# A change to a kernel

A Trainium2 kernel in raw Bass for eight cores. Each change is traced through the code before it is run; then its result is given, and at the end why.

## The inputs

From the reference program:

~~~python
kernel_name = 'mk_conv_preact_d4_conv_nchw128_921e75'
~~~

The reference program's inputs, by name, type and shape, before any split over the cores:

~~~text
x: float32 [4, 128, 128, 128]
L0_conv_ln_w: float32 [128]
L0_conv_ln_b: float32 [128]
L0_conv_W_in: float32 [512, 128]
L0_conv_conv_w: float32 [256, 4]
L0_conv_conv_b: float32 [256]
L0_conv_W_xproj: float32 [40, 256]
L0_conv_W_dt: float32 [256, 8]
L0_conv_b_dt: float32 [256]
L0_conv_A_log: float32 [256, 16]
L0_conv_D: float32 [256]
L0_conv_W_out: float32 [128, 256]
L1_conv_w_kg: float32 [36, 32, 3, 3]
L1_conv_b_kg: float32 [36]
L1_conv_w_pw: float32 [128, 32, 1, 1]
L1_conv_b_pw: float32 [128]
L2_conv_weight: float32 [8, 128, 128, 3, 3]
L2_conv_bias_e: float32 [8, 128]
L2_conv_fc_w: float32 [8, 128]
L2_conv_fc_b: float32 [8]
L2_conv_se_w1: float32 [16, 128]
L2_conv_se_w2: float32 [128, 16]
L3_conv_weight: float32 [128, 128, 3, 3]
L3_conv_conv_bias: float32 [128]
L3_conv_bias: float32 [1]
~~~

## The kernel

This version passes the check below. Parts that the changes do not touch are left out, as marked.

~~~python
from contextlib import ExitStack
import numpy as np
import concourse.bass as bass
from concourse import mybir
from concourse.bass import ds
F32 = mybir.dt.float32
F32R = mybir.dt.float32r
ALU = mybir.AluOpType
ACT = mybir.ActivationFunctionType
CORES = 8
BATCH, C, H, W = 4, 128, 128, 128
ROWS = 4
T = ROWS * W
TILES = H // ROWS
SPLIT = CORES // BATCH
OWN = TILES // SPLIT
HALVES = 2
DS = 16
D_CONV = 4
QUADS = 4
STATES = 4
GROUPS = DS // STATES
UNITS = HALVES * GROUPS
NUNITS = UNITS * TILES
X_BUFS, DA_BANKS, ZS_BUFS, U_BUFS = 5, 3, 3, 2
B_ROW, C_ROW = 32, 48
TAPS = 9
PRODUCTS = (0, 3, 1, 2)
PAIRS = W // 2
# ... lines 30 to 40 stand in the diff
SILU = "silu_and_others"
AT = {
    "norm_in": -12, "variance": -11, "xn": -10, "xc1": -10, "xc0": -9, "silu": -8,
    "xdbl": -7, "dt": -6, "delta": -5, "du": -4, "rep0": -4, "rep1": -2,
    "b0": -4, "b1": -3, "b2": -2, "b3": -2, "c1": -2, "c3": 1,
    "skip0": -1, "skip1": 3, "gate0": 6, "gate1": 10, "project": 12, "stats": 15,
# ... lines 47 to 50 left out
def tile_at(w, stage):
    t, left = divmod(w - AT[stage], UNITS)
    return t if left == 0 and 0 <= t < TILES else None
# ... lines 54 to 66 left out
def shape_tables():
# ... lines 68 to 84 left out
    fw = np.zeros((W, MODES, 2))
# ... lines 86 to 98 left out
    tb = np.zeros((4, ROWS, 4, 2, ROWS, W))
    for j in range(4):
        for r in range(ROWS):
            for fy in range(4):
                ph = two_pi * (4 * j + fy) * w
                tb[j, r, fy, 0, r], tb[j, r, fy, 1, r] = np.cos(ph) / (H * W), -np.sin(ph) / (H * W)
    tb = tb.reshape(C, ROWS * PAIRS, 2)
    return {
# ... lines 107 to 109 left out
        "t_fw": fw.reshape(W, 32), "t_fh": fh.reshape(H, 64), "t_rot": rot.reshape(1, -1),
        "t_ta": ta.reshape(C, TILES * 32), "t_tb": np.stack([tb[:, :, 0], -tb[:, :, 1]], 1).reshape(C, T),
    }
def build(nc, io, out):
    ctx = ExitStack()
    with ctx:
        def sb(name, shape, dt=F32):
            return ctx.enter_context(nc.sbuf_tensor(name, shape, dt))
        def sem(name):
            return ctx.enter_context(nc.semaphore(name))
# ... lines 120 to 134 stand in the diff
        (ln_w, ln_b, eps_gn, b_kg, b_pw, b_e, b_l3, b_one) = (cols[:, k:k + 1] for k in range(8))
        x_bias, z_bias, conv_b, dt_b, d_skip = (cols[:, 8 + 2 * k:10 + 2 * k] for k in range(5))
# ... lines 137 to 143 stand in the diff
        stats = sb("stats", [C, TILES, 6])
        tile_sums = sb("tile_sums", [C, 2, TILES])
        def carve(tensor):
            at = [0]
            def take(n):
# ... lines 149 to 160 left out
        b_sb = [take(T) for _ in range(GROUPS)]
# ... lines 162 to 183 left out
        fw, fh, rot = take(2 * MODES), take(4 * MODES), take(4 * T)
        win = [take(6 * PADW).rearrange("p (r w) -> p r w", r=6) for _ in range(2)]
        out_buf = [take(T) for _ in range(2)]
        over = take(2 * T)
        gated = [over[:, T * k:T * (k + 1)] for k in range(2)]
        win.append(over[:, 0:6 * PADW].rearrange("p (r w) -> p r w", r=6))
        dft_flat = take(TILES * C)
        w_half = [dft_flat[:, 0:TAPS * C].rearrange("p (k o) -> p k o", k=TAPS), w2]
        w_mid = [v.rearrange("p (k o) -> p k o", k=6) for v in (
            dft_flat[:, TAPS * C:(TAPS + 6) * C], w_c.rearrange("p k c -> p (k c)")[:, 0:6 * C])]
# ... lines 194 to 197 left out
        dft_wt = dft_flat.rearrange("p (f c) -> p f c", f=2 * MODES)
        rot_tmp = gated[0]
        lower_half = take(1)
        mid2 = take(ROWS * PAIRS).rearrange("p (r j) -> p r j", r=ROWS)
# ... lines 202 to 204 left out
        w_hl = [sb(f"w_hl{k}", [C, 3 * len(PRODUCTS), C], F32R) for k in range(2)]
        tap_sel = w_hl[0][:, 0:TAPS, :]
        SIZE = len(PRODUCTS) * WIN_ROWS * PAIRS
        def transformed(flat):
            return flat.rearrange("p (c r j) -> p c r j", c=len(PRODUCTS), r=WIN_ROWS)
        v_parts = [sb(f"v_part{k}", [C, SIZE], F32R)[:, :] for k in range(2)]
        by_column = [v[:, 0:ROWS * PADW].rearrange("p (r w) -> p r w", r=ROWS) for v in v_parts]
# ... lines 212 to 230 stand in the diff
            gshift_ready g_ready cen_ready sq_ready var_ready lnv_ready rs_ready hist_done xn_ready
            xc_ready z_ready u_ready zs_ready xdbl_ready dts_ready dt_ready abs_done relu_done exp_done
            sp_ready delta_ready du_ready skip_done cbc_ready drive_ready da_ready
            scan_ready st_saved prod_ready pprod_ready sums_done gate_done proj_ready x0_upd
            selectors win1 bycol_ps byhigh_ready bylow_ready kern_ready kh_ready kl_ready bc_ready prod1_ready addp_done
# ... lines 236 to 242 stand in the diff
        x_first = [sem(f"x_first{k}") for k in range(8)]
        delta_in, du_in = ([sem(f"{n}_in{h}") for h in range(HALVES)] for n in ("delta", "du"))
        b_in, c_in = [sem(f"b_in{g}") for g in range(GROUPS)], {g: sem(f"c_in{g}") for g in c_sb}
        stored = [sem(f"stored{p}") for p in range(2)]
        def px(i, rows=ROWS, up=0):
            return xres[:, ds(W * (1 - up) + T * i, rows * W)]
        def tiles(tile, count=TILES):
            for i in range(count):
                tile(i, i % 2, min(i, 2), min(count - 1 - i, 2))
        loads = [
            (square[:, :], io["t_square"]), (w_in_raw, io["w_in"]), (conv_rows, io["conv_rows"].partition_broadcast(C)),
            (w_x[:, :, :], io["w_x"]), (w_dt[:, :, :], io["w_dt"]), (w_out[:, :, :], io["w_out"]),
# ... lines 255 to 266 left out
        LATE = 16 * len(late)
# ... lines 268 to 272 left out
        def _(sp):
            sp.sem_inc(S["x1_upd"], RING)
# ... lines 275 to 288 left out
            for w in steps():
                for g in range(GROUPS):
                    t = tile_at(w, f"b{g}")
                    if t is not None:
                        sp.wait_ge(S["dts_ready"], t + 1)
                        if t:
                            sp.wait_ge(S["drive_ready"], UNITS * (t - 1) + GROUPS + g + 1)
                        spread(b_sb[g], t, B_ROW + g, b_in[g])
                for g in c_sb:
                    t = tile_at(w, f"c{g}")
                    if t is not None:
                        sp.wait_ge(S["dts_ready"], t + 1)
                        if t:
                            sp.wait_ge(S["pprod_ready"], pooled(UNITS * (t - 1) + GROUPS + g + 1))
                        spread(c_sb[g], t, C_ROW + g, c_in[g])
                for h in range(HALVES):
                    t = tile_at(w, f"rep{h}")
                    if t is not None:
                        sp.wait_ge(S["delta_ready"], t + 1)
                        if t:
                            sp.wait_ge(S["da_ready"], QUADS * (UNITS * (t - 1) + GROUPS * (h + 1)))
                        replicate(t, h, delta, delta_rep, delta_in)
                        sp.wait_ge(S["du_ready"], t + 1)
                        if t:
                            sp.wait_ge(S["drive_ready"], UNITS * (t - 1) + GROUPS * (h + 1))
                        replicate(t, h, du, du_rep, du_in)
            sp.wait_ge(S["xc_ready"], HALVES * TILES)
            for dst, src in kernels:
                sp.dma_start(dst, src).then_inc(S["kernels_in"], 16)
            sp.wait_ge(S["x0_upd"], TILES)
            for dst, src in late:
                sp.dma_start(dst, src).then_inc(S["late_in"], 16)
            for i in range(TILES):
                sp.wait_ge(S["dftw_ready"], i + 1)
                sp.dma_start(dft_wt[ROWS * i:ROWS * (i + 1), :, :], dft_w[:, i, :]).then_inc(S["dftt_ready"], 16)
            def store(i, p, seen, left):
                sp.wait_ge(S["out_ready"], i + 1)
                sp.dma_start(out[:, T * i:T * (i + 1)], out_buf[p]).then_inc(stored[p], 16)
            tiles(store, OWN)
            for p in range(2):
                sp.wait_ge(stored[p], 16 * (OWN // 2))
        @block.tensor
        def _(pe):
            def mm(dst, lhs, rhs, start=True, stop=True):
                return pe.matmul(dst, lhs, rhs, start=start, stop=stop)
            pe.wait_ge(S["weights_in"], loaded)
            for k in range(4):
                last_mm = mm(bank[2][:, k:k + 1], w_in_raw[:, C * k:C * (k + 1)], ln_b)
            last_mm.then_inc(S["prep_pe"], 1)
            def group_norm(layer):
                s = layer + 1
# ... lines 340 to 346 stand in the diff
            def bcast_c(q):
                t, k = divmod(q, UNITS)
                pe.wait_ge(S["dts_ready"], t + 1)
                if vectored(q):
                    pe.wait_ge(S["prod_ready"], vectored(q))
                mm(c_ps[:, :], c_sel[:, k % GROUPS, :], dts[t % 2]).then_inc(S["cbc_ready"], 1)
            def skip(t, h):
# ... lines 354 to 356 left out
                mm(y_ps[h][:, :], w_skip[:, h, :], u[t % U_BUFS][:, h, :], stop=False).then_inc(S["skip_done"], 1)
            def sums(q):
                h, n = divmod(q % UNITS, GROUPS)
# ... lines 360 to 363 left out
                for d in range(QUADS):
                    m = mm(y_ps[h][32 * d:32 * (d + 1), :], sum_sel[:, :], chain[q % X_BUFS][:, d, :],
                           start=False, stop=(n == GROUPS - 1))
# ... lines 367 to 373 left out
            for w in steps():
                t = tile_at(w, "silu")
                if t is not None:
                    for n, h in enumerate((1, 0)):
                        pe.wait_ge(S["u_ready"], HALVES * t + n + 1)
                        mm(mid_ps[h][:, :], w_z[:, C * h:C * (h + 1)], xn[:, D_CONV - 1:]).then_inc(S["z_ready"], 1)
# ... lines 380 to 390 left out
                if t is not None:
                    pe.wait_ge(S["gate_done"], HALVES * (t + 1))
                    pe.wait_ge(S["delta_ready"], min(t + 3, TILES))
# ... lines 394 to 398 left out
                if t is not None:
# ... lines 400 to 402 left out
                    mm(mid_ps[0][:, :], center, g_tile).then_inc(S["cen_ready"], 1)
                t = tile_at(w, "variance")
                if t is not None:
# ... lines 406 to 408 left out
                    mm(mid_ps[1][:, :], meanmat, sq).then_inc(S["var_ready"], 1)
# ... lines 410 to 420 left out
                if t is not None:
                    pe.wait_ge(S["zs_ready"], HALVES * (t + 1))
                    pe.wait_ge(S["dts_ready"], t + 1)
                    for h in range(HALVES):
                        mm(mid_ps[h][:, :], w_dt[:, h, :], dts[t % 2]).then_inc(S["dt_ready"], 1)
# ... lines 426 to 441 left out
            def pointwise(t, p):
# ... lines 443 to 445 left out
                mm(bank[p][:, :], w_pw[:, :], prods[p][:, 0, :], start=False).then_inc(S["pw_ready"], 1)
# ... lines 447 to 460 left out
            def tile1(t, p, seen, left):
                for k in range(TAPS):
# ... lines 463 to 465 left out
                    mm(bank[4 + (TAPS * t + k) % BC_BANKS][:, :], tap_sel[:, k, :], hl[p][:, :]).then_inc(S["bc_ready"], 1)
# ... lines 467 to 474 left out
            tiles(tile1)
            for k in range(TAPS - BC_BANKS, TAPS):
                pointwise_tap(TILES - 1, 1, k)
            group_norm(2)
            pe.wait_ge(S["late_in"], LATE)
            pe.wait_ge(S["avg_ready"], 1)
            mm(work0[:, 0:1], se_w1, avg).then_inc(S["se1_ps"], 1)
            pe.wait_ge(S["se1_ready"], 1)
            mm(work1[:, 0:1], se_w2, se_mid).then_inc(S["se2_ps"], 1)
            def conv(t, p, layer, stop=True):
                pe.wait_ge(S[f"v_low{layer}"], t + 1)
                if t >= 2:
                    pe.wait_ge(S[f"conv{layer}_done"], 2 * (t - 1))
                for c in range(len(PRODUCTS)):
                    dst = conv_ps[layer][p][c // 2][:, ROWS * PAIRS * (c % 2):ROWS * PAIRS * (c % 2 + 1)]
                    for ky in range(3):
                        for w_part, x_part in ((0, 0), (0, 1), (1, 0)):
                            m = mm(dst.rearrange("p (r j) -> p r j", r=ROWS), w_hl[w_part][:, 3 * c + ky, :],
                                   v_hl[p][x_part][:, c, ky:ky + ROWS, :],
                                   start=(ky == 0 and w_part == x_part and (stop or c != 1)),
# ... lines 495 to 528 stand in the diff
                m = mm(work0[:, 32 * fy:32 * (fy + 1)], dft_wt[:, 2 * fy + 1, :], fh[:, 32:64], start=False)
            m.then_inc(S["spec_ps"], 1)
            pe.wait_ge(S["w_split"], 2)
            pe.wait_ge(S["dftw_ready"], TILES)
            conv(0, 0, 3, False)
            for k in range(TAPS):
                pe.wait_ge(S["xt_ready"], k + 1)
                if k == CONV_AT:
                    conv(1, 1, 3, False)
                for j in range(4):
                    m = mm(o_ps[j][:, 0:C], x_tap[:, k, C * j:C * (j + 1)], w3[:, k, :],
                           start=(k == 0), stop=(k == TAPS - 1))
            m.then_inc(S["o_ps"], 1)
            def low_rows(t, p):
                pe.wait_ge(S["ta_ready"], t + 1)
                for j in range(4):
                    m = mm(low_ps[p][32 * j:32 * (j + 1), 0:C], ta[p], o_t[:, j, :])
# ... lines 546 to 548 left out
            def tile3(t, p, seen, left):
                if seen == 2:
                    conv(t, p, 3, False)
                if left:
                    low_rows(t + 1, 1 - p)
                pe.wait_ge(S["low_ready"], t + 1)
                mm(conv_ps[3][p][0][:, :], low[p], tab_b, start=False).then_inc(S["conv3_ready"], 1)
            tiles(tile3, OWN)
        @block.scalar
        def _(act):
            act.wait_ge(S["prep_pool"], 1)
            for dst, src in loads:
                act.dma_start(dst, src).then_inc(S["weights_in"], 16)
            act.preload_act_table_set(LN_EXP)
            act.wait_ge(S["weights_in"], loaded)
            act.activation(a_neg[:, :], a_neg[:, :], ACT.Exp).then_inc(S["prep_act"], 1)
# ... lines 565 to 571 stand in the diff
            act.wait_ge(S["prep_dve"], D_CONV + 2)
            act.wait_ge(S["prep_pool"], 3)
            def save(q):
                k = q % UNITS
                act.wait_ge(S["scan_ready"], QUADS * (q + 1))
                act.activation(state[:, QUADS * k:QUADS * (k + 1)].unsqueeze(2),
                               chain[q % X_BUFS][:, :, T - 1:T], ACT.Copy).then_inc(S["st_saved"], 1)
            def decay(i):
                q, d = divmod(i, QUADS)
                t, k = divmod(q, UNITS)
                h = k // GROUPS
# ... lines 583 to 585 left out
                act.activation(da_ps[i % DA_BANKS][:, :], delta_rep[h][:, d, :], ACT.Exp,
                               scale=a_neg[:, QUADS * k + d:QUADS * k + d + 1]).then_inc(S["da_ready"], 1)
            def gates(t):
# ... lines 589 to 592 left out
                for n, h in enumerate((1, 0)):
                    act.wait_ge(S["xc_ready"], HALVES * t + n + 1)
                    first = D_CONV - 1 if t == 0 else 0
                    for c in range(first):
                        act.activation(u[t % U_BUFS][:, h, c:c + 1], mid_ps[h][:, c:c + 1], ACT.Silu,
                                       bias=u_bias[:, c, h:h + 1])
                    act.activation(u[t % U_BUFS][:, h, first:T], mid_ps[h][:, first:T], ACT.Silu,
                                   bias=u_bias[:, D_CONV - 1, h:h + 1]).then_inc(S["u_ready"], 1)
                if t >= ZS_BUFS:
                    act.wait_ge(S["proj_ready"], t - ZS_BUFS + 1)
                for n, h in enumerate((1, 0)):
                    act.wait_ge(S["z_ready"], HALVES * t + n + 1)
                    act.activation(zs[t % ZS_BUFS][:, h, :], mid_ps[h][:, :], ACT.Silu,
                                   bias=z_bias[:, h:h + 1]).then_inc(S["zs_ready"], 1)
                act.preload_act_table_set(LN_EXP)
            def after_decay(w, n):
                t = tile_at(w, "norm_in")
                if t is not None and n == 0:
                    act.wait_ge(S["gshift_ready"], 1)
                    if t:
                        act.wait_ge(S["xn_ready"], t)
                        act.wait_ge(S["z_ready"], HALVES * t)
                        act.activation(xn[:, 0:D_CONV - 1], xn[:, T:T + D_CONV - 1], ACT.Copy).then_inc(S["hist_done"], 1)
                        act.wait_ge(S["hist_done"], t)
                    act.activation(g_tile, px(t), ACT.Identity, scale=grstd, bias=gshift).then_inc(S["g_ready"], 1)
# ... lines 618 to 621 left out
                if t is not None and n == 1:
                    act.wait_ge(S["var_ready"], t + 1)
                    act.activation(rs, mid_ps[1][:, :], ACT.Ln, bias=eps_gn).then_inc(S["lnv_ready"], 1)
                if t is not None and n == 2:
                    act.wait_ge(S["lnv_ready"], t + 1)
                    act.activation(rs, rs, ACT.Exp, scale=-0.5).then_inc(S["rs_ready"], 1)
                t = tile_at(w, "xdbl")
                if t is not None and n == 1:
# ... lines 630 to 634 left out
                    act.activation(dts[t % 2], mid_ps[1][:, :], ACT.Copy).then_inc(S["dts_ready"], 1)
# ... lines 636 to 642 left out
                if t is not None and n < HALVES:
# ... lines 644 to 646 left out
                    act.activation(tmp[:, n, :], mid_ps[n][:, :], ACT.Abs, bias=dt_b[:, n:n + 1]).then_inc(S["abs_done"], 1)
                    act.wait_ge(S["abs_done"], HALVES * t + n + 1)
                    act.activation(mid_ps[n][:, :], mid_ps[n][:, :], ACT.Relu,
                                   bias=dt_b[:, n:n + 1]).then_inc(S["relu_done"], 1)
                if t is not None and n == 2:
                    act.wait_ge(S["abs_done"], HALVES * (t + 1))
                    act.activation(tmp, tmp, ACT.Exp, scale=-1.0).then_inc(S["exp_done"], 1)
                if t is not None and n == 3:
                    act.wait_ge(S["exp_done"], t + 1)
                    act.activation(tmp, tmp, ACT.Ln, bias=1.0).then_inc(S["sp_ready"], 1)
# ... lines 657 to 660 left out
            def keep_squares(t):
                act.wait_ge(S["x0_upd"], t + 1)
                act.wait_ge(S["neg_ready"], 1)
                act.wait_ge(S["xn_ready"], min(t + 4, TILES))
# ... lines 665 to 679 left out
            def high_columns(t):
                act.wait_ge(S["bycol_ps"], t + 1)
                act.activation(by_column[0][:, :, 1:W + 1], bank[2][:, :].rearrange("p (r w) -> p r w", r=ROWS),
                               ACT.Copy).then_inc(S["byhigh_ready"], 1)
            def high_kernels(t, p):
                act.wait_ge(S["kern_ready"], t + 1)
                act.activation(hl[p][:, :], bank[3][:, :], ACT.Identity, bias=b_kg).then_inc(S["kh_ready"], 1)
# ... lines 687 to 694 left out
            def window1(t):
                if t == 0:
                    act.wait_ge(S["gshift_ready"], 2)
# ... lines 698 to 705 left out
            def tile1(t, p, seen, left):
                if t + WINS1 - 1 < TILES:
                    window1(t + WINS1 - 1)
                if t == W2_AT:
                    act.wait_ge(S["late_in"], LATE)
                    act.activation(w_half[0], w2, ACT.Copy, scale=0.5).then_inc(S["w_halved"], 1)
# ... lines 712 to 721 left out
            act.wait_ge(S["bc_ready"], TAPS * TILES)
            round_weights(w_parts[0])
            group_norm(2)
            def window2(t, p):
                if t == 0:
                    act.wait_ge(S["gshift_ready"], 3)
# ... lines 728 to 732 left out
            act.activation(se_mid, work0[:, 0:1], ACT.Relu).then_inc(S["se1_ready"], 1)
            act.wait_ge(S["se2_ps"], 1)
            act.activation(se_exp, work1[:, 0:1], ACT.Exp, scale=-1.0).then_inc(S["seexp_ready"], 1)
            def high_products(t, p, layer):
                act.wait_ge(S[f"v_ready{layer}"], 3 * (t + 1))
                if t >= 2:
                    act.wait_ge(S[f"conv{layer}_ready"], t - 1)
                act.activation(v_hl[p][0], v_win[p], ACT.Copy).then_inc(S[f"v_high{layer}"], 1)
            def copy_m2(t, layer):
                act.wait_ge(S[f"conv{layer}_ready"], t + 1)
                if t:
                    act.wait_ge(S[f"mixed{layer}"], 2 * t)
# ... lines 745 to 781 stand in the diff
            for j in range(4):
                a = act.activation(o_t[:, j, :], o_ps[j][:, 0:C], ACT.Copy)
            a.then_inc(S["o_ready"], 1)
            def tile3(t, p, seen, left):
                act.wait_ge(S["low_ps"], t + 1)
                if seen == 2:
                    act.wait_ge(S["conv3_ready"], t - 1)
                act.activation(low[p], low_ps[p][:, 0:C], ACT.Copy).then_inc(S["low_ready"], 1)
                copy_m2(t, 3)
                if left == 2:
                    high_products(t + 2, p, 3)
            tiles(tile3, OWN)
        @block.gpsimd
        def _(pool):
            pool.memset(ones[:, :], 1.0)
            pool.memset(cols[:, :], 0.0)
            pool.memset(state[:, :], 0.0).then_inc(S["prep_pool"], 1)
            pool.wait_ge(S["weights_in"], loaded)
            for k in range(GROUPS):
                pool.tensor_copy(c_sel[:, k, :].rearrange("p (r j) -> p r j", j=STATES),
# ... lines 802 to 805 left out
            pool.tensor_tensor(w_c[:, :, :], conv_rows, w_in_raw[:, 0:2 * C].unsqueeze(1).broadcast_to(
                [C, D_CONV, HALVES * C]), ALU.mult).then_inc(S["prep_pool"], 1)
            pool.wait_ge(S["prep_pool"], 2)
            pool.tensor_scalar(w_c[:, :, :], w_c[:, :, :], ln_w, None, ALU.mult).then_inc(S["prep_pool"], 1)
            for w in steps():
                t = tile_at(w, "du")
                if t is not None:
                    pool.wait_ge(S["delta_ready"], t + 1)
                    pool.tensor_tensor(du, delta, u[t % U_BUFS], ALU.mult).then_inc(S["du_ready"], 1)
                q = unit(w + 2)
                if q is not None:
# ... lines 817 to 822 left out
                    pool.tensor_tensor(chain[q % X_BUFS], du_rep[h],
                                       b_sb[g].unsqueeze(1).broadcast_to([C, QUADS, T]),
                                       ALU.mult).then_inc(S["drive_ready"], 1)
                q = unit(w)
                if q is not None and on_pool(q):
# ... lines 828 to 832 left out
                    pool.tensor_tensor(x, x, c_sb[g].unsqueeze(1).broadcast_to([C, QUADS, T]),
                                       ALU.mult).then_inc(S["pprod_ready"], 1)
            def tile1(t, p, seen, left):
                pr = prods[p]
                for half in range(2):
                    pool.wait_ge(S["prod1_ready"], TAPS * t + 4 * (half + 1) + BC_BANKS)
                    lo = 4 * half
                    pool.tensor_tensor(pr[:, lo:lo + 2, :], pr[:, lo:lo + 2, :], pr[:, lo + 2:lo + 4, :],
                                       ALU.add).then_inc(S["addp_done"], 1)
                pool.wait_ge(S["addp_done"], 3 * t + 2)
                pool.tensor_tensor(pr[:, 0:2, :], pr[:, 0:2, :], pr[:, 4:6, :],
                                   ALU.add).then_inc(S["addp_done"], 1)
                pool.wait_ge(S["addp_done"], 3 * t + 3)
                pool.tensor_tensor(pr[:, 0, :], pr[:, 0, :], pr[:, 1, :], ALU.add).then_inc(S["sump_ready"], 1)
            tiles(tile1, TILES - 1)
            def transform(t, p, layer):
# ... lines 849 to 851 left out
                even, odd = (win[p][:, :, lo:lo + W].rearrange("p r (j c) -> p r j c", c=2)[:, :, :, 0] for lo in (2, 1))
                first, third = (win[p][:, :, lo:lo + W].rearrange("p r (j c) -> p c r j", c=2) for lo in (0, 2))
                pool.tensor_tensor(v_win[p][:, 0:2, :, :], first, third, ALU.subtract)
                pool.tensor_tensor(v_win[p][:, 2, :, :], odd, even, ALU.add)
                pool.tensor_tensor(v_win[p][:, 3, :, :], even, odd, ALU.subtract).then_inc(S[f"v_ready{layer}"], 3)
# ... lines 857 to 865 stand in the diff
            def phases(t, p):
                if t >= 2:
                    pool.wait_ge(S["low_ps"], t - 1)
                pool.tensor_tensor(ta[p], tab_a[:, ds(32 * t, 32)], ones[:, 0:1].broadcast_to([C, 32]),
                                   ALU.mult).then_inc(S["ta_ready"], 1)
            phases(0, 0)
            def tile3(t, p, seen, left):
                if left:
                    phases(t + 1, 1 - p)
                if left == 2:
                    transform(t + 2, p, 3)
            tiles(tile3, OWN)
        @block.vector
        def _(dve):
            def tile_stats(i):
                dve.bn_stats(stats[:, i, :], px(i)).then_inc(S["stats_done"], 1)
            def prepare():
# ... lines 883 to 890 left out
                for k in range(1, D_CONV):
                    dve.wait_ge(done, k)
                    dve.tensor_tensor(w_sum[:, k, :], w_sum[:, k - 1, :], conv_w[:, :, D_CONV - 1 - k],
                                      ALU.add).then_inc(done, 1)
                dve.wait_ge(done, D_CONV)
                dve.tensor_tensor(u_bias, w_sum, x_bias.unsqueeze(1).broadcast_to([C, D_CONV, HALVES]),
                                  ALU.mult).then_inc(done, 1)
# ... lines 898 to 900 left out
                dve.tensor_scalar(a_neg[:, :], a_neg[:, :], -1.0, None, ALU.mult).then_inc(done, 1)
# ... lines 902 to 910 left out
            def moments():
                done = S["totals_ready"]
                dve.tensor_reduce(totals, tile_sums[:, :, :], mybir.AxisListType.X, ALU.add).then_inc(done, 1)
                dve.wait_ge(done, 1)
                dve.tensor_scalar(mv, totals, 1.0 / (H * W), None, ALU.mult).then_inc(done, 1)
                dve.wait_ge(done, 2)
                dve.tensor_tensor(dmean, mv[:, 0:1], neg_mean, ALU.add).then_inc(done, 1)
                dve.wait_ge(done, 3)
                dve.tensor_scalar(neg_dmean, dmean, -1.0, None, ALU.mult).then_inc(done, 1)
                dve.wait_ge(done, 4)
                dve.scalar_tensor_tensor(out=mv[:, 1:2], in0=dmean, scalar=neg_dmean, in1=mv[:, 1:2], op0=ALU.mult,
                                         op1=ALU.add).then_inc(S["mv_ready"], 1)
            def group_norm(layer):
                s = layer + 1
                dve.wait_ge(S["stats_done"], TILES * s)
                dve.memset(spare, 0.0)
                if layer == 1:
                    moments()
                else:
                    dve.bn_aggr(mv, stats[:, :, :].rearrange("p t s -> p (t s)")).then_inc(S["mv_ready"], 1)
                dve.wait_ge(S["mv_ready"], s)
                dve.wait_ge(S["gmean_ps"], s)
                dve.tensor_copy(gmean, work0[:, 0:1]).then_inc(S["gmean_ready"], 1)
                dve.wait_ge(S["gmean_ready"], 2 * s - 1)
                dve.tensor_tensor(dmean, mv[:, 0:1], gmean, ALU.subtract).then_inc(S["gmean_ready"], 1)
                dve.wait_ge(S["gmean_ready"], 2 * s)
                dve.scalar_tensor_tensor(out=gvar, in0=dmean, scalar=dmean, in1=mv[:, 1:2], op0=ALU.mult,
                                         op1=ALU.add).then_inc(S["gvar_ready"], 1)
                dve.wait_ge(S["grstd_ready"], s)
                dve.scalar_tensor_tensor(out=gshift, in0=gmean, scalar=-1.0, in1=grstd, op0=ALU.mult,
                                         op1=ALU.mult).then_inc(S["gshift_ready"], 1)
            def normalise(dst, src):
                return dve.tensor_scalar(dst, src, gmean, grstd, ALU.subtract, ALU.mult)
            def window(i, p, counter):
                normalise(win[p][:, :, 1:W + 1],
                          px(i, 6, 1).rearrange("p (r w) -> p r w", r=6)).then_inc(S[counter], 1)
            def pad_rows():
                for r in (0, H + 1):
                    dve.tensor_scalar(xres[:, W * r:W * (r + 1)], ident, 0.0, gmean, ALU.mult,
                                      ALU.add).then_inc(S["pads_done"], 1)
                dve.wait_ge(S["pads_done"], WINS1 + 2)
            group_norm(0)
            dve.tensor_scalar(neg_mean, gmean, -1.0, None, ALU.mult).then_inc(S["neg_ready"], 1)
            done = S["prep_dve"]
            dve.wait_ge(S["prep_pe"], 1)
            def scan(q, d):
# ... lines 957 to 964 left out
                dve.tensor_tensor_scan(x, da_ps[i % DA_BANKS][:, :], x,
                                       state[:, QUADS * k + d:QUADS * k + d + 1],
                                       ALU.mult, ALU.add).then_inc(S["scan_ready"], 1)
            def read_out(q):
# ... lines 969 to 971 left out
                dve.tensor_tensor(x, x, c_ps[:, :].unsqueeze(1).broadcast_to([C, QUADS, T]),
                                  ALU.mult).then_inc(S["prod_ready"], 1)
            def after_scan(w, d):
                t = tile_at(w, "xn")
                if t is not None and d == 1:
                    dve.wait_ge(S["rs_ready"], t + 1)
                    dve.wait_ge(S["cen_ready"], t + 1)
                    dve.tensor_tensor(xn[:, D_CONV - 1:], mid_ps[0][:, :], rs, ALU.mult).then_inc(S["xn_ready"], 1)
# ... lines 980 to 994 left out
            for w in steps():
# ... lines 996 to 1000 left out
                for h in range(HALVES):
                    t = tile_at(w, f"gate{h}")
                    if t is not None:
                        dve.wait_ge(S["sums_done"], UNITS * t + GROUPS * (h + 1))
                        dve.wait_ge(S["zs_ready"], HALVES * (t + 1))
                        z = zs[t % ZS_BUFS][:, h, :]
                        dve.tensor_tensor(z, y_ps[h][:, :], z, ALU.mult).then_inc(S["gate_done"], 1)
            group_norm(1)
            for p in range(WINS1):
                dve.memset(win[p][:, :, 0:1], 0.0)
                dve.memset(win[p][:, :, W + 1:W + 2], 0.0).then_inc(S["pads_done"], 1)
# ... lines 1012 to 1021 left out
            def low_columns(t):
                dve.wait_ge(S["byhigh_ready"], t + 1)
                dve.tensor_tensor(by_column[1][:, :, 1:W + 1], bank[2][:, :].rearrange("p (r w) -> p r w", r=ROWS),
                                  by_column[0][:, :, 1:W + 1].bitcast(F32), ALU.subtract).then_inc(S["bylow_ready"], 1)
            def rest(t, p):
                dve.wait_ge(S["kh_ready"], t + 1)
                dve.scalar_tensor_tensor(out=hl[p][64:128, :], in0=bank[3][64:128, :],
                                         scalar=b_kg[64:128, :], in1=hl[p][64:128, :].bitcast(F32),
                                         op0=ALU.add, op1=ALU.subtract).then_inc(S["kl_ready"], 1)
            def update1(t, p):
                dve.wait_ge(S["pw_ready"], t + 1)
                dve.scalar_tensor_tensor(out=px(t), in0=bank[p][:, :], scalar=b_pw, in1=px(t),
                                         op0=ALU.add, op1=ALU.add).then_inc(S["x1_upd"], 1)
            def stats1(t):
                dve.wait_ge(S["x1_upd"], t + 1 + RING)
# ... lines 1037 to 1039 left out
            def mix_weights(of):
# ... lines 1041 to 1043 left out
                dve.tensor_tensor(plus, g[0], g[2], ALU.add).then_inc(S["w_mixed"], 1)
# ... lines 1045 to 1047 left out
                dve.tensor_tensor(plus, plus, g[1], ALU.add).then_inc(S["w_mixed"], 1)
            def tile1(t, p, seen, left):
                if seen == 2:
                    dve.wait_ge(S["pw_ready"], t - 1)
                for k in range(TAPS):
                    dve.wait_ge(S["bc_ready"], TAPS * t + k + 1)
                    dve.tensor_tensor(prods[p][:, k, :].rearrange("p (r w) -> p r w", r=ROWS),
                                      bank[4 + (TAPS * t + k) % BC_BANKS][:, :].rearrange("p (r w) -> p r w", r=ROWS),
                                      win[t % WINS1][:, k // 3:k // 3 + ROWS, k % 3:k % 3 + W],
                                      ALU.mult).then_inc(S["prod1_ready"], 1)
# ... lines 1058 to 1068 left out
            def split_weights(of):
                dve.wait_ge(S["w_rounded"], of + 1)
                for c, w in enumerate(w_parts[of]):
                    m = dve.tensor_tensor(w_hl[1][:, 3 * c:3 * (c + 1), :], w,
                                          w_hl[0][:, 3 * c:3 * (c + 1), :].bitcast(F32), ALU.subtract)
                m.then_inc(S["w_split"], 1)
# ... lines 1075 to 1080 left out
            dve.tensor_tensor(avg, dmean, grstd, ALU.mult).then_inc(S["avg_ready"], 1)
# ... lines 1082 to 1085 left out
            def outputs(t, p, layer, bias):
                product = [b[:, lo:lo + ROWS * PAIRS] for b in conv_ps[layer][p] for lo in (0, ROWS * PAIRS)]
                m0, m3, m1, _ = (v.rearrange("p (r j) -> p r j", r=ROWS) for v in product)
                pair = gated[p].rearrange("p (r j c) -> p c r j", r=ROWS, c=2)
                dve.wait_ge(S[f"mid_ready{layer}"], t + 1)
                for c, op in enumerate((ALU.add, ALU.subtract)):
                    dve.scalar_tensor_tensor(out=pair[:, c], in0=m1, scalar=bias, in1=mid2, op0=ALU.add,
                                             op1=op).then_inc(S[f"mixed{layer}"], 1)
                dve.wait_ge(S[f"mixed{layer}"], 2 * t + 2)
                for c, (m, op) in enumerate(((m0, ALU.add), (m3, ALU.subtract))):
                    dve.tensor_tensor(pair[:, c], pair[:, c], m, op).then_inc(S[f"conv{layer}_done"], 1)
            def update2(t, p):
                dve.wait_ge(S["conv2_done"], 2 * t + 2)
                dve.wait_ge(S["win2"], min(t + 2, TILES))
                dve.scalar_tensor_tensor(out=px(t), in0=gated[p], scalar=se, in1=px(t), op0=ALU.mult,
                                         op1=ALU.add).then_inc(S["x2_upd"], 1)
            def stats2(t):
                dve.wait_ge(S["x2_upd"], t + 1)
                tile_stats(t)
            low_products(0, 0, 2)
            dve.wait_ge(S["seexp_ready"], 1)
            dve.tensor_scalar(se, se_exp, 1.0, None, ALU.add).then_inc(S["seadd_ready"], 1)
# ... lines 1108 to 1113 stand in the diff
                outputs(t, p, 2, b_e)
                if t == W3_AT + 2:
                    mix_weights(1)
# ... lines 1117 to 1157 stand in the diff
            def rotate(dst, src, axis, k):
                cos, sin = (rot[:, T * (2 * axis + a):T * (2 * axis + a + 1)] for a in range(2))
                x4, s4, r4 = (v.rearrange("p (y r x) -> p y r x", y=MODES, r=2) for v in (src, sin, rot_tmp))
                for r in range(2):
                    dve.tensor_tensor(r4[:, :, r, :], x4[:, :, 1 - r, :], s4[:, :, r, :], ALU.mult)
                dve.tensor_tensor(dst, src, cos, ALU.mult).then_inc(S["rot1_done"], 1)
# ... lines 1164 to 1170 stand in the diff
                rotate(x_tap[:, k, :], x_tap[:, of, :], axis, k)
                if k == CONV_AT - 1:
                    low_products(1, 1, 3)
            def store_tile(t, p):
                dve.wait_ge(S["conv3_done"], 2 * t + 2)
                if t >= 2:
                    dve.wait_ge(stored[p], 16 * (t // 2))
                dve.tensor_tensor(out_buf[p], gated[p], px(t), ALU.add).then_inc(S["out_ready"], 1)
            def tile3(t, p, seen, left):
                if seen and left:
                    low_products(t + 1, 1 - p, 3)
                outputs(t, p, 3, b_l3)
                if t + 3 < OWN:
                    dve.wait_ge(S["v_ready3"], 3 * (t + 2))
                    window(t + 3, 1 - p, "win3")
                store_tile(t, p)
            tiles(tile3, OWN)
def kernel(**inputs):
# ... lines 1189 to 1202 left out
    w_x = np.concatenate([dt_cols, zeros[:, 8:B_ROW], b_cols, c_cols, zeros], axis=1)
    w_kg, w_pw = np.zeros((C, 3, C), np.float32), np.zeros((C, C), np.float32)
    kg = x["L1_conv_w_kg"].reshape(4, TAPS, 32, 3, 3).transpose(0, 4, 2, 3, 1)
    for g in range(4):
        rows = slice(32 * g, 32 * (g + 1))
# ... lines 1208 to 1232 left out
    for core in range(CORES):
# ... lines 1234 to 1245 left out
    for core in range(CORES):
# ... lines 1247 to 1249 left out
~~~

## The check

Each version is built for the chip and then run in the instruction-level simulator with its race detector on. The run must end, and the outputs must be finite and agree with the reference within bounds. A version can fail by a data race, a semaphore race, a deadlock, NaN or inf, wrong values, a read of memory that it has not written, or a refusal by the build. The simulator fills memory that was never written with NaN and refuses most reads of bytes that still belong to an earlier tile.

## Change 1, to the kernel above

~~~diff
--- before.py
+++ after.py
@@ -30,11 +30,10 @@
 WIN_ROWS = ROWS + 2
 KERNELS = 4 * TAPS
 MODES = 16
-RING, SPECTRUM_RING = 2, 4
+RING = 2
 BC_BANKS = 4
 WINS1, W2_AT, W3_AT, CONV_AT = 3, 6, 6, 5
-DFT_LAG, KEEP_LAG, NORM_LEAD = 2, 3, 2
-WINDOW_AT = OWN + 4, OWN + 5
+TURN_LAG, DFT_LAG, TURNED_LAG, KEEP_LAG = 1, 2, 3, 4
 BY_COLUMNS_AT, LOW_AT, JOIN_AT, REST_AT = (4, 5, 6), 0, (1, 3), 6
 PADW = W + 2
 LN_EXP = "natural_log_exp_and_others"
@@ -120,15 +119,14 @@
         xres = sb("xres", [C, (H + 2) * W])
         square = sb("square", [C, 4 * C])
         ident, center, meanmat, groupmat = (square[:, C * k:C * (k + 1)] for k in range(4))
-        c_sel = sb("c_sel", [C, GROUPS, C])
+        w_early = sb("w_early", [C, GROUPS * C + 5 * HALVES * C])
+        c_sel = w_early[:, 0:GROUPS * C].rearrange("p (g c) -> p g c", g=GROUPS)
+        w_z, w_x, w_dt, w_out, w_skip = (w_early[:, GROUPS * C + HALVES * C * n:GROUPS * C + HALVES * C * (n + 1)]
+                                         for n in range(5))
+        w_x, w_dt, w_out, w_skip = (v.rearrange("p (h c) -> p h c", h=HALVES) for v in (w_x, w_dt, w_out, w_skip))
         sum_sel = sb("sum_sel", [C, C // QUADS])
         hl = [sb(f"hl{p}", [C, T], F32R) for p in range(2)]
         w_c = sb("w_c", [C, D_CONV, HALVES * C])
-        w_z = sb("w_z", [C, HALVES * C])
-        w_x = sb("w_x", [C, HALVES, C])
-        w_dt = sb("w_dt", [C, HALVES, C])
-        w_out = sb("w_out", [C, HALVES, C])
-        w_skip = sb("w_skip", [C, HALVES, C])
         a_neg = sb("a_neg", [C, UNITS * QUADS])
         state = sb("state", [C, UNITS * QUADS])
         cols = sb("cols", [C, 64])
@@ -137,7 +135,7 @@
         gmean, grstd, dmean, gvar, se, avg, se_mid, se_exp, glog, spare, gshift = (
             cols[:, 18 + k:19 + k] for k in range(11))
         mv = cols[:, 30:32]
-        neg_mean, neg_dmean, totals = cols[:, 56:57], cols[:, 57:58], cols[:, 58:60]
+        neg_mean, neg_dmean, totals, dc_shift = cols[:, 56:57], cols[:, 57:58], cols[:, 58:60], cols[:, 60:61]
         conv_w = cols[:, 32:40].rearrange("p (h k) -> p h k", h=HALVES)
         w_sum, u_bias = (cols[:, lo:lo + 8].rearrange("p (k h) -> p k h", h=HALVES) for lo in (40, 48))
         ones = sb("ones", [C, 1])
@@ -212,19 +210,20 @@
         shift_rounded = v_parts[0][:, ROWS * PADW:ROWS * PADW + 3 * C].rearrange("p (k m) -> p k m", k=3)
         with nc.sbuf_tensor("over", [C, RING * TAPS * T], F32) as over:
             prods = [over[:, TAPS * T * p:TAPS * T * (p + 1)].rearrange("p (k t) -> p k t", k=TAPS) for p in range(2)]
-            row_t, g_norm = ([over[:, T * (k + lo):T * (k + lo + 1)] for k in range(SPECTRUM_RING)]
-                             for lo in (0, SPECTRUM_RING))
             dft_w = over[:, TAPS * T:TAPS * T + TILES * C].rearrange("p (t c) -> p t c", t=TILES)
             x_tap = prods[1]
         v_parts += [sb(f"v_part{2 + k}", [C, SIZE], F32R)[:, :] for k in range(2)]
         v_hl = [[transformed(v_parts[2 * p + k]) for k in range(2)] for p in range(2)]
-        v_win = [transformed(v) for v in (sb("v_win", [C, SIZE])[:, :], dft_flat[:, 18 * C:18 * C + SIZE])]
+        v_win = [transformed(v) for v in (sb("v_win", [C, SIZE])[:, :], w_early[:, 0:SIZE])]
         assert 3 * SIZE <= TAPS * T
         bank = [ctx.enter_context(nc.psum_tensor(f"bank{k}", [C, T], F32)) for k in range(8)]
         work0, work1 = bank[0], bank[1]
         da_ps, c_ps, mid_ps, y_ps = bank[0:DA_BANKS], bank[3], bank[4:6], bank[6:8]
         o_ps = bank[1:4] + bank[6:7]
         low_ps = bank[2:4]
+        row_t, row_ps = out_buf, bank[6:8]
+        dft_ps = [bank[1][:, C * n:C * (n + 1)] for n in range(2)]
+        gvar_ps = work0[:, 1:2]
         conv_ps = {2: ((bank[2], bank[3]), (bank[4], bank[5])), 3: ((bank[4], bank[5]), (bank[7], bank[0]))}
         names = """weights_in kernels_in late_in prep_pool prep_dve prep_pe prep_act
             stats_done neg_ready totals_ready mv_ready gmean_ps gmean_ready gvar_ready gvar_ps glog_ready grstd_ready
@@ -236,7 +235,7 @@
             sump_ready pw_ready x1_upd
             avg_ready se1_ps se1_ready se2_ps seexp_ready seadd_ready se_ready
             w_rounded w_split w_halved w_mixed win2 v_ready2 v_high2 v_low2 conv2_ready mid_ready2 mixed2 conv2_done x2_upd
-            g3_upper g3_lower rowt_ps rowt_ready dftw_ps dftw_ready dftt_ready spec_ps
+            rowt_ps dc_ready rowt_ready dftw_ps dftw_ready dftt_ready spec_ps
             xt_ready rot1_done o_ps o_ready ta_ready low_ps low_ready
             own_rows win3 v_ready3 v_high3 v_low3 conv3_ready mid_ready3 mixed3 conv3_done out_ready pads_done""".split()
         S = {n: sem(n) for n in names}
@@ -340,7 +339,7 @@
                 pe.wait_ge(S["mv_ready"], s)
                 mm(work0[:, 0:1], groupmat, mv[:, 0:1]).then_inc(S["gmean_ps"], 1)
                 pe.wait_ge(S["gvar_ready"], s)
-                mm(work1[:, 0:1], groupmat, gvar).then_inc(S["gvar_ps"], 1)
+                mm(gvar_ps, groupmat, gvar).then_inc(S["gvar_ps"], 1)
             group_norm(0)
             pe.wait_ge(S["prep_dve"], D_CONV + 2)
             pe.wait_ge(S["prep_pool"], 3)
@@ -495,34 +494,32 @@
                                    stop=(ky == 2 and w_part == 1 and (stop or c >= 2)))
                 return m
             pe.wait_ge(S["w_split"], 1)
-            def tile2(t, p, seen, left):
-                conv(t, p, 2).then_inc(S["conv2_ready"], 1)
-            tiles(tile2)
-            group_norm(3)
             def turn_rows(t):
-                k = t % SPECTRUM_RING
-                if t < OWN:
-                    pe.wait_ge(S["g3_upper"], t + 1)
-                else:
-                    pe.wait_ge(S["g3_lower"], t - OWN + 1)
-                if t >= SPECTRUM_RING:
-                    pe.wait_ge(S["rowt_ready"], t - SPECTRUM_RING + 1)
+                pe.wait_ge(S["x2_upd"], t + 1)
+                if t >= 2:
+                    pe.wait_ge(S["rowt_ready"], t - 1)
                 for r in range(ROWS):
-                    m = pe.transpose(bank[k][:, W * r:W * (r + 1)], g_norm[k][:, W * r:W * (r + 1)], ident)
+                    m = pe.transpose(row_ps[t % 2][:, W * r:W * (r + 1)],
+                                     xres[:, W * (1 + ROWS * t + r):W * (2 + ROWS * t + r)], ident)
                 m.then_inc(S["rowt_ps"], 1)
             def dft_rows(t):
-                k = t % SPECTRUM_RING
                 pe.wait_ge(S["rowt_ready"], t + 1)
-                if t >= SPECTRUM_RING:
-                    pe.wait_ge(S["dftw_ready"], t - SPECTRUM_RING + 1)
+                if t >= 2:
+                    pe.wait_ge(S["dftw_ready"], t - 1)
                 for r in range(ROWS):
-                    m = mm(bank[4 + k][32 * r:32 * (r + 1), 0:C], fw, row_t[k][:, W * r:W * (r + 1)])
+                    m = mm(dft_ps[t % 2][32 * r:32 * (r + 1), :], fw, row_t[t % 2][:, W * r:W * (r + 1)])
                 m.then_inc(S["dftw_ps"], 1)
-            for t in range(TILES + DFT_LAG):
-                if t < TILES:
-                    turn_rows(t)
+            for t in range(TILES):
+                conv(t, t % 2, 2).then_inc(S["conv2_ready"], 1)
+                if t >= TURN_LAG:
+                    turn_rows(t - TURN_LAG)
                 if t >= DFT_LAG:
                     dft_rows(t - DFT_LAG)
+            turn_rows(TILES - 1)
+            dft_rows(TILES - 2)
+            dft_rows(TILES - 1)
+            group_norm(3)
+            pe.wait_ge(S["grstd_ready"], 4)
             pe.wait_ge(S["dftt_ready"], 16 * TILES)
             for fy in range(MODES):
                 mm(work0[:, 32 * fy:32 * (fy + 1)], dft_wt[:, 2 * fy, :], fh[:, 0:32], stop=False)
@@ -565,7 +562,7 @@
             def group_norm(layer):
                 s = layer + 1
                 act.wait_ge(S["gvar_ps"], s)
-                act.activation(glog, work1[:, 0:1], ACT.Ln, bias=eps_gn).then_inc(S["glog_ready"], 1)
+                act.activation(glog, gvar_ps, ACT.Ln, bias=eps_gn).then_inc(S["glog_ready"], 1)
                 act.wait_ge(S["glog_ready"], s)
                 act.activation(grstd, glog, ACT.Exp, scale=-0.5).then_inc(S["grstd_ready"], 1)
             group_norm(0)
@@ -745,37 +742,40 @@
                 act.activation(mid2, conv_ps[layer][t % 2][1][:, ROWS * PAIRS:].rearrange("p (r j) -> p r j", r=ROWS),
                                ACT.Copy).then_inc(S[f"mid_ready{layer}"], 1)
             window2(1, 1)
+            def copy_turned(t):
+                act.wait_ge(S["rowt_ps"], t + 1)
+                if t >= 2:
+                    act.wait_ge(S["dftw_ps"], t - 1)
+                act.activation(row_t[t % 2], row_ps[t % 2][:, :], ACT.Copy).then_inc(S["rowt_ready"], 1)
+            def keep_rows(t):
+                act.wait_ge(S["dftw_ps"], t + 1)
+                act.activation(dft_w[:, t, :], dft_ps[t % 2], ACT.Copy).then_inc(S["dftw_ready"], 1)
             def tile2(t, p, seen, left):
                 if seen == 2:
                     copy_m2(t - 2, 2)
                 high_products(t, p, 2)
+                if t >= TURNED_LAG:
+                    copy_turned(t - TURNED_LAG)
+                if t >= KEEP_LAG:
+                    keep_rows(t - KEEP_LAG)
                 if left == 2:
                     window2(t + 2, p)
                 if t == W3_AT:
                     act.wait_ge(S["w_split"], 1)
                     act.activation(w_half[1], w3, ACT.Copy, scale=0.5).then_inc(S["w_halved"], 1)
             tiles(tile2)
-            for t in range(TILES - 2, TILES):
-                copy_m2(t, 2)
-            group_norm(3)
+            copy_m2(TILES - 2, 2)
+            copy_turned(TILES - 3)
+            keep_rows(TILES - 4)
+            copy_m2(TILES - 1, 2)
+            copy_turned(TILES - 2)
+            keep_rows(TILES - 3)
             act.wait_ge(S["w_mixed"], 6)
             round_weights(w_parts[1])
-            def normalise_tile(t):
-                k = t % SPECTRUM_RING
-                if t == OWN:
-                    act.wait_ge(S["gshift_ready"], 4)
-                act.wait_ge(S["rowt_ps"], t - SPECTRUM_RING + 1)
-                act.activation(g_norm[k], px(t), ACT.Identity, scale=grstd, bias=gshift).then_inc(S["g3_lower"], 1)
-            def copy_turned(t):
-                k = t % SPECTRUM_RING
-                act.wait_ge(S["rowt_ps"], t + 1)
-                if t >= SPECTRUM_RING:
-                    act.wait_ge(S["dftw_ps"], t - SPECTRUM_RING + 1)
-                act.activation(row_t[k], bank[k][:, :], ACT.Copy).then_inc(S["rowt_ready"], 1)
-            for t in range(TILES):
-                if OWN <= t + NORM_LEAD < TILES:
-                    normalise_tile(t + NORM_LEAD)
-                copy_turned(t)
+            copy_turned(TILES - 1)
+            keep_rows(TILES - 2)
+            keep_rows(TILES - 1)
+            group_norm(3)
             for p in range(2):
                 high_products(p, p, 3)
             act.wait_ge(S["o_ps"], 1)
@@ -857,9 +857,8 @@
             def tile2(t, p, seen, left):
                 transform(t, p, 2)
             tiles(tile2)
-            pool.wait_ge(S["dftw_ps"], TILES)
+            pool.wait_ge(S["v_low2"], TILES)
             transform(0, 0, 3)
-            pool.wait_ge(S["spec_ps"], 1)
             transform(1, 1, 3)
             pool.wait_ge(S["late_in"], LATE)
             pool.wait_ge(S["o_ready"], 1)
@@ -1108,6 +1107,11 @@
             dve.wait_ge(S["seadd_ready"], 1)
             dve.reciprocal(se, se).then_inc(S["se_ready"], 1)
             dve.wait_ge(S["se_ready"], 1)
+            def take_half(j, rows=ROWS):
+                lo, hi, own = W * ROWS * j, W * (ROWS * j + rows), OWN * T
+                dve.copy_predicated(xres[:, lo:hi], lower_half.bitcast(mybir.dt.int32).broadcast_to([C, hi - lo]),
+                                    xres[:, own + lo:own + hi]).then_inc(S["own_rows"], 1)
+            dve.wait_ge(S["late_in"], LATE)
             def tile2(t, p, seen, left):
                 if left:
                     low_products(t + 1, 1 - p, 2)
@@ -1117,41 +1121,22 @@
                 if seen:
                     stats2(t - 1)
                 update2(t, p)
+                if t > OWN:
+                    dve.wait_ge(S["x2_upd"], t + 1)
+                    dve.wait_ge(S["rowt_ps"], t - OWN + 1)
+                    take_half(t - OWN)
             tiles(tile2)
             stats2(TILES - 1)
             group_norm(3)
             pad_rows()
-            def normalise_tile(t):
-                k = t % SPECTRUM_RING
-                if t >= SPECTRUM_RING:
-                    dve.wait_ge(S["rowt_ps"], t - SPECTRUM_RING + 1)
-                normalise(g_norm[k], px(t)).then_inc(S["g3_upper"], 1)
-            def keep_rows(t):
-                dve.wait_ge(S["dftw_ps"], t + 1)
-                dve.tensor_copy(dft_w[:, t, :], bank[4 + t % SPECTRUM_RING][:, 0:C]).then_inc(S["dftw_ready"], 1)
-            def take_half(lo, hi):
-                own = OWN * T
-                dve.copy_predicated(xres[:, lo:hi], lower_half.bitcast(mybir.dt.int32).broadcast_to([C, hi - lo]),
-                                    xres[:, own + lo:own + hi]).then_inc(S["own_rows"], 1)
-            dve.wait_ge(S["late_in"], LATE)
-            for t in range(TILES + KEEP_LAG):
-                if t < OWN:
-                    normalise_tile(t)
-                if t >= KEEP_LAG:
-                    keep_rows(t - KEEP_LAG)
-                if OWN <= t < 2 * OWN:
-                    if t == OWN:
-                        dve.wait_ge(S["g3_upper"], OWN)
-                    take_half(T * (t - OWN), T * (t - OWN + 1))
-                if t == OWN // 2:
-                    split_weights(1)
-                if t in WINDOW_AT:
-                    dve.wait_ge(S["own_rows"], t - OWN + 1)
-                    window(WINDOW_AT.index(t), WINDOW_AT.index(t), "win3")
-            dve.wait_ge(S["g3_lower"], 1)
-            dve.wait_ge(S["own_rows"], OWN)
-            take_half(OWN * T, OWN * T + 2 * W)
+            dve.wait_ge(S["rowt_ps"], TILES)
+            take_half(0)
+            take_half(OWN, 2)
+            dve.tensor_scalar(dc_shift, gshift, float(H * W), None, ALU.mult).then_inc(S["dc_ready"], 1)
             dve.wait_ge(S["own_rows"], OWN + 1)
+            for t in range(2):
+                window(t, t, "win3")
+            split_weights(1)
             low_products(0, 0, 3)
             dve.wait_ge(S["v_ready3"], 3)
             window(2, 0, "win3")
@@ -1164,7 +1149,10 @@
                 dve.wait_ge(S["rot1_done"], k)
                 dve.tensor_tensor(dst, dst, rot_tmp, ALU.add).then_inc(S["xt_ready"], 1)
             dve.wait_ge(S["spec_ps"], 1)
-            dve.tensor_copy(x_tap[:, 0, :], work0[:, :]).then_inc(S["xt_ready"], 1)
+            dve.wait_ge(S["dc_ready"], 1)
+            dve.tensor_scalar(x_tap[:, 0, 1:T], work0[:, 1:T], grstd, None, ALU.mult)
+            dve.scalar_tensor_tensor(out=x_tap[:, 0, 0:1], in0=work0[:, 0:1], scalar=grstd, in1=dc_shift,
+                                     op0=ALU.mult, op1=ALU.add).then_inc(S["xt_ready"], 1)
             for k in range(1, TAPS):
                 axis, of = (1, k - 1) if k % 3 else (0, k - 3)
                 dve.wait_ge(S["xt_ready"], k)
~~~

### Trace

1. Hunks in order.
   - Constants: SPECTRUM_RING, NORM_LEAD and WINDOW_AT go. TURN_LAG 1, DFT_LAG 2, TURNED_LAG 3 and KEEP_LAG 4 come in.
   - c_sel, w_z, w_x, w_dt, w_out and w_skip become views of `w_early`.
   - `dc_shift` takes cols 60.
   - `v_win[1]` moves to w_early. `row_t` becomes out_buf, `row_ps` banks 6 and 7, `dft_ps` two column ranges of bank 1, and `gvar_ps` column 1 of bank 0.
   - g3_upper and g3_lower go, and dc_ready comes in.
   - PE: the row transposes and the row DFT move into the conv2 loop and read raw xres.
   - ACT: copy_turned and keep_rows join tile2, and group_norm(3) moves later.
   - Pool: waits on v_low2 instead of dftw_ps and spec_ps.
   - DVE: take_half moves into tile2, then come dc_shift, split_weights later, and a scaled spectrum copy.

2. w_early. Its width is 4*128 + 5*256 = 1792 and SIZE is 4*6*64 = 1536, so the slice is inside. The w_early weights are layer 0 operands in every printed use. `transform(1, 1, 2)` writes these bytes only in layer 2, behind layer 1, which needed the layer 0 updates. The loads name w_x, w_dt and w_out by 3-D views, and those exist.

3. Can the early DMA into dft_flat hit live data? SP waits `dftw_ready, i + 1` and writes partitions 4i..4i+3. w_half[0] and w_mid[0] lie in dft_flat and serve the first weight mix. PE waits `w_split, 1` before conv(0), and dftw_ready follows that. The second mix uses w2 and w_c. v_win[1] has left dft_flat. dft_w begins at TAPS*T of `over`, and the three SIZE tensors end at 4608 = TAPS*T, so the ranges are disjoint. Lines 194-197 are left out.

4. Is there a cycle in the tile2 pipeline? Take PE iteration 10.
   - conv(10) runs, then turn_rows(9) waits x2_upd 10. That needs update2(9), hence mid_ready2 10, hence copy_m2(9), the first item of ACT iteration 11, which needs conv2_ready 10, already posted.
   - ACT iteration 10 before it needs copy_turned(7), so rowt_ps 8 from PE iteration 8, and keep_rows(6), so dftw_ps 7, also from PE iteration 8.
   - dft_rows(8) then waits rowt_ready 9, from copy_turned(8) in ACT iteration 11. That needs rowt_ps 9 from PE iteration 9.
   
   No cycle appears. In the tail, turn_rows(31) needs copy_m2(31), which ACT issues before copy_turned(31). That also closes.

5. The rings by bytes.
   - turn_rows(t) waits rowt_ready t-1, so copy_turned(t-2) has read row_ps.
   - copy_turned(t) waits dftw_ps t-1, so row_t[t%2] has been consumed.
   - dft_rows(t) waits dftw_ready t-1, so the same column range was kept at t-2.
   
   Each byte range is covered.

6. The rings by bank. row_ps entries are whole banks, 6 and 7, and conv2 uses 2 to 5. But `dft_ps = [bank[1][:, C * n:C * (n + 1)] for n in range(2)]` puts both slots in bank 1. Can dft_rows(t) write one slot while ACT's keep_rows(t-1) reads the other? dft_rows(t) waits rowt_ready t+1 and dftw_ready t-1, which cover copy_turned(t) and keep_rows(t-2). keep_rows(t-1) comes after copy_turned(t) on ACT and waits dftw_ps t, from dft_rows(t-1). Neither waits for the other.

7. The end by hand. PE issues turn_rows(31), dft_rows(30), dft_rows(31). ACT issues copy_turned(31), keep_rows(30), keep_rows(31). dft_rows(31) waits rowt_ready 32 and dftw_ready 30, the latter from keep_rows(29), already past. When copy_turned(31) ends, PE is released to write bank 1 columns 128..255 in partition groups 0, 32, 64 and 96. ACT's next instruction, keep_rows(30), wants dftw_ps 31. dft_rows(30) could run as soon as turn_rows(31) had been issued, because copy_turned(30) was long done, so that count is normally met already. ACT then reads bank 1 columns 0..127 on all 128 partitions while PE writes the same bank in all four quadrants. The Trainium skill's PSUM page says that two engines on one bank and quadrant at once collide even at disjoint columns, and that the guard must be by bank. This pair has no such guard.

8. The same pair recurs mid-loop. At ACT iteration 11, copy_turned(8) releases dft_rows(8) in slot 0, and keep_rows(7) follows on slot 1. PE may be late there because turn_rows(9) precedes dft_rows(8), so an overlap depends on timing. The ordering is equally absent. The removed code held each DFT tile in its own bank, `bank[4 + k]`.

9. group_norm(3) in bank 0. gvar is written after gvar_ready, which follows the DVE read of gmean. The spectrum matmuls wait `grstd_ready, 4`, after ACT's read of gvar_ps. This bank is ordered. Bank 1 is not touched again until o_ps, after w_split 2, which follows ACT's keep_rows(31).

10. take_half. At t = 17, j = 1: padded rows 4..7 are image rows 3..6, in tiles 0 and 1. It waits rowt_ps 2, so both have been transposed, and x2_upd 18 covers the source rows 67..70. At t = 31, j = 15: it writes up to image row 62 and waits rowt_ps 16. After the loop take_half(0) reads padded rows 64..67 before take_half(16, 2) writes 64 and 65, in DVE order and behind rowt_ps 32. own_rows counts 15 + 2 = 17 = OWN+1. lower_half is behind the LATE wait.

11. Algebra. The forward transform is linear, so normalising afterwards is grstd times the spectrum plus gshift*H*W at the real DC entry, element 0. The 1/(H*W) sits in the inverse table. gshift is written before pad_rows, whose pads_done wait covers later DVE instructions, so the dc_shift read is behind its write. dc_ready covers its use. PSUM is only one input in each of the two new DVE operations.

12. Weights and windows. round_weights(1) overwrites w_hl[0] after copy_m2(31), which waited conv2_ready 32. split_weights(1) waits w_rounded 2. Pool's v_low2 32 covers the readers of v_win. Lines 849-851 are left out, so the win3 wait in transform is not visible. out_buf is next written in store_tile, long after the last dft_rows.

13. Weighing. Bytes, counts, the algebra and progress all close on the printed lines. What stays open is bank 1: PE dft_rows(t) against ACT keep_rows(t-1), unordered throughout and released together at the tail. The forecast is a PSUM bank conflict reported as a race. The remaining doubt is whether the detector judges by bank or only by bytes.

Verdict before the run: it fails with a data race (chance of passing: 30 in 100).

### Result

The version failed with a data race.

~~~text
PsumBankConflict: PSUM bank conflict (core 0): PE WRITE(bank1) and the earlier Activation READ(bank1) both use PSUM bank 1, partitions 0-31, and nothing orders them: the earlier instruction is Activation instruction #2012 and engine PE is only synchronized with Activation instructions through #2011.
Prior Instruction I-14189 : ACT Activation wait:S[dftw_ps]>=1 out=[dt.float32@over_set+4608:[[9216, 128], [1, 128]]] in=[dt.float32@bank1_set:[[512, 128], [1, 128]], 0, 1, 0] func=ActivationFunctionType.Copy  update:S[dftw_ready]++1
Current Instruction I-6392 :  PE Matmult wait:S[rowt_ready]>=2 out=[dt.float32@bank1_set+128:[[512, 32], [1, 128]]] in=[dt.float32@arena_set+7800:[[15364, 128], [1, 128]], dt.float32@arena_set+3584:[[15364, 128], [1, 32]]] start_tensor_calc=True stop_tensor_calc=True tile_size=(128, 32) tile_position=(0, 0) 
~~~

## Trying a fix

Step 6 found it: the PE write at bank1_set+128 is dft_rows(1), released by `rowt_ready` 2, and the Activation read waiting `dftw_ps` 1 is keep_rows(0). Both DFT slots share bank 1, so dft_rows(t) must wait for keep_rows(t-1), not keep_rows(t-2).

~~~diff
--- before.py
+++ after.py
@@ -505,6 +505,6 @@
             def dft_rows(t):
                 pe.wait_ge(S["rowt_ready"], t + 1)
-                if t >= 2:
-                    pe.wait_ge(S["dftw_ready"], t - 1)
+                if t:
+                    pe.wait_ge(S["dftw_ready"], t)
                 for r in range(ROWS):
                     m = mm(dft_ps[t % 2][32 * r:32 * (r + 1), :], fw, row_t[t % 2][:, W * r:W * (r + 1)])
~~~

Each DFT write now follows every earlier keep_rows read of bank 1. The added wait closes no cycle: keep_rows(t-1) directly follows copy_turned(t), which PE already awaited, and needs only dft_rows(t-1), issued before. In the tail, keep_rows(30) needs `dftw_ps` 31, posted before dft_rows(31). No bank or buffer moves. The doubt left is a later fault, in take_half, group_norm(3) or the scaled spectrum, that the stop at the second DFT tile hid. Chance of passing: 77 in 100.

The patched version failed with a data race.

~~~text
RaceCondition: Single-core race (core 0)
WRITE(xres) without proper synchronization with prior op READ(xres) which is DVE instruction #2100, but this WRITE is only synchronized with DVE instructions through #2099.
Prior Instruction I-21620 : DVE CopyPredicated wait:S[rowt_ps]>=32 out=[dt.float32@xres_set:[[16640, 128], [1, 512]]] in=[dt.int32@arena_set+13432:[[15364, 128], [0, 512]], dt.float32@xres_set+8192:[[16640, 128], [1, 512]]]  update:S[own_rows]++1
Current Instruction I-21621 : DVE CopyPredicated out=[dt.float32@xres_set+8192:[[16640, 128], [1, 256]]] in=[dt.int32@arena_set+13432:[[15364, 128], [0, 256]], dt.float32@xres_set+16384:[[16640, 128], [1, 256]]]  update:S[own_rows]++1
~~~

### A second try, on top of the first

The bank 1 fault is gone, and one it hid now shows. Both lines of the message are DVE copies to `xres`. The prior one, take_half(0), reads 512 elements from 8192 = OWN*T, padded rows 64 to 67. The current one, take_half(OWN, 2), writes 256 from 8192, rows 64 and 65. The change put them back to back after the loop; the old code waited `own_rows`, OWN between them. DVE order, on which step 10 relied, does not count as completion. `own_rows` stands at 15 after t = 17 to 31 and at 16 = OWN after take_half(0), so that wait must return. In the loop, copies j = 1 to 15 touch pairwise disjoint ranges; update2's result and the pad rows are waited for, and `own_rows`, OWN + 1 guards the windows.

~~~diff
--- before.py
+++ after.py
@@ -1132,4 +1132,5 @@
             dve.wait_ge(S["rowt_ps"], TILES)
             take_half(0)
+            dve.wait_ge(S["own_rows"], OWN)
             take_half(OWN, 2)
             dve.tensor_scalar(dc_shift, gshift, float(H * W), None, ALU.mult).then_inc(S["dc_ready"], 1)
~~~

The wait for 16 is met by take_half(0), the sixteenth increment, and only then are rows 64 and 65 overwritten. It can block nothing, since all sixteen copies are already issued on DVE. The later DVE reads are guarded: gshift by the `pads_done` wait, dc_shift by `dc_ready`, the two spectrum pieces by `xt_ready`. The doubt left is layer 3, not yet reached, where left-out lines decide the waits of transform and low_products. Chance of passing: 78 in 100.

The patched version passed the check.

The run confirms both waits together under the check; it tests neither alone in a passing version, and the patched version was not run on a chip. They cure the two faults. Given up is the overlap of `dft_rows(t)` with `keep_rows(t-1)`, which one shared bank forbids. Slots in separate banks, as before the change, would also do, given order against the new bank's other users.

## Why change 1 failed

PSUM is to be guarded by bank and quadrant, not by address: the rule is in the Trainium skill's PSUM page. Before the change each slot of the DFT ring had its own bank, `bank[4 + k]`, so a wait for the slot's own last reader was also a wait for the bank's.

The second fault has a rule of its own. The check wants a counted wait or an explicit drain before a DVE write over bytes that an earlier DVE instruction reads; issue order alone is not enough. The removed `dve.wait_ge(S["own_rows"], OWN)` supplied it.

A chip would be at risk from the first: by that page such a collision, when the accesses overlap in time, raises an error and mostly gives the reader wrong data. Whether a chip would meet the second is not shown by these runs; that wait is shown only to be what the check asks for. Not run on a chip.

The trace in hindsight. Step 6 decided the first result, by finding no wait between `dft_rows(t)` and `keep_rows(t-1)`. Step 7 followed the tail, while the message names the first pair, t = 1; step 8 had said that the gap runs through the loop.

Step 9 holds. DVE reaches `split_weights(1)` only after its own group_norm(3), which waits `grstd_ready` 4, and ACT issues that increment after `keep_rows(31)`. PE's `pe.wait_ge(S["dftw_ready"], TILES)`, 32, orders the later use of bank 1 directly as well.

Step 10 closed `take_half(0)` against `take_half(OWN, 2)` on DVE order alone. The second run reported exactly that pair, so step 13's count of what closes was one pair too generous.

The first result settles step 13's doubt: the detector judges by bank. Steps 3 and 12 note left-out lines; the patched version passed with them as they are.

To carry over. When a ring of PSUM slots is packed into fewer banks, check each write against the readers of every other slot in that bank as well as its own slot's, unless they keep to different quadrants. When a loop is taken apart, keep a wait that covers the first of two DVE instructions where the second overwrites what the first reads.
